# A change to a kernel

A Trainium2 kernel in raw Bass. Each change is traced through the code before it is run; then its result is given, and at the end why.

## The inputs

From the reference program:

~~~python
kernel_name = 'mk_gps_d1_gnn_r8_1d8c5e'
~~~

The reference program's inputs, by name, type and shape:

~~~text
x: float32 [2500, 1024]
src: int32 [42500]
dst: int32 [42500]
edge_weight: float32 [42500]
L0_gnn_W: float32 [1024, 1024]
L0_mix_Wq: float32 [1024, 1024]
L0_mix_bq: float32 [1024]
L0_mix_Wk: float32 [1024, 1024]
L0_mix_bk: float32 [1024]
L0_mix_Wv: float32 [1024, 1024]
L0_mix_bv: float32 [1024]
L0_mix_weights: float32 [16, 64, 64]
L0_ffn_w_gate: float32 [512, 1024]
L0_ffn_w_up: float32 [512, 1024]
L0_ffn_w_down: float32 [1024, 512]
~~~

## The kernel

This version passes the check below. Parts that the changes do not touch are left out, as marked.

~~~python
import numpy as np
import concourse.bass as bass
from concourse import mybir
F32 = mybir.dt.float32
F32R = mybir.dt.float32r
BF16 = mybir.dt.bfloat16
I32 = mybir.dt.int32
U32 = mybir.dt.uint32
ALU = mybir.AluOpType
ACT = mybir.ActivationFunctionType
AX = mybir.AxisListType
P = 128
NODES = 2500
EDGES = 42500
D = 1024
KT = D // P
INNER = 512
HEADS = 16
HD = D // HEADS
ROWS = 125
TILES = NODES // ROWS
GT = 4
GN = GT * ROWS
GROUPS = TILES // GT
LN_EPS = 1e-5
QUANT_EPS = 1e-5
ROUND = 1.5 * 2.0 ** 23
A_PITCH = 2560
CH_BLOCK = 8
PAIRS = CH_BLOCK // 2
FULL = EDGES // P
TAIL = EDGES - FULL * P
AHEAD = 2
PER_IT = 4
ITERS = 2 * GROUPS
BLOCKS = AHEAD + PER_IT * ITERS
CHUNKS = BLOCKS * CH_BLOCK
ROWS_C = CHUNKS + 2 * CH_BLOCK
assert CHUNKS * P >= EDGES
CT = ROWS_C // 4
SBUF_AT = 16640
SMALL_AT = SBUF_AT
KEYS_AT = SMALL_AT + 4096
W_AT = KEYS_AT + 5 * 4 * ROWS_C
S_AT = W_AT + 2 * 4 * KT * D
E_AT = S_AT + 4 * TILES * D
END_AT = 229368
def split_rows(eng, dst, src, sem):
    cut = 112
    eng.dma_start(dst[0:cut], src[0:cut]).then_inc(sem, 16)
    eng.dma_start(dst[cut:ROWS], src[cut:ROWS]).then_inc(sem, 16)
def layer_kernel(nc, x, src, dst, edge_weight, W, Wq, bq, Wk, bk, Wv, bv, mix_w, w_gate, w_up, w_down, out):
    A = nc.dram_tensor("A_dense", (A_PITCH, A_PITCH), F32).ap()
    key_d = nc.dram_tensor("key_rows", (ROWS_C, P), F32).ap()
    ew_d = nc.dram_tensor("weight_rows", (ROWS_C, P), F32).ap()
    xnT_d = nc.dram_tensor("xnT", (TILES, P, KT, ROWS), F32).ap()
    uT_d = nc.dram_tensor("uT", (2, P, KT, NODES), F32).ap()
    z_d = nc.dram_tensor("z", (NODES, D), F32).ap()
    r_d = nc.dram_tensor("r", (NODES, D), F32).ap()
    wT_d = nc.dram_tensor("ternary", (12, P, D), BF16).ap()
    cursor = {}
    def zone(label, at, end):
        cursor[label] = at
        def put(name, shape, dt=F32):
            size = 2 if dt == BF16 else 4
            here = cursor[label]
            cursor[label] = here + (int(np.prod(shape[1:])) * size + 31) // 32 * 32
            assert cursor[label] <= end, (name, cursor[label], end)
            return nc.alloc_sbuf_tensor_at(name, shape, dt, offset=here)
        return put
# ... lines 71 to 84 left out
    norms = small("norms", [P, 8, 2])
    w_slot = small("w_slot", [P, 2, CH_BLOCK])
    to_dummy = small("to_dummy", [P, 2, CH_BLOCK])
    cell_slot = small("cell_slot", [P, 2, CH_BLOCK], U32)
    wabs = small("wabs", [P, 12])
    wsum = small("wsum", [P, 3])
# ... lines 91 to 94 left out
    u_back = small("u_back", [P, TILES])
    h_sc = small("h_sc", [P, 2, 4])
    keys = zone("keys", KEYS_AT, W_AT)
    key = keys("key", [P, ROWS_C])
    ew = keys("ew", [P, ROWS_C])
    away = keys("away", [P, ROWS_C])
    wtot = keys("wtot", [P, ROWS_C])
    dup = keys("dup", [P, ROWS_C])
    late_keys = zone("late_keys", KEYS_AT + 4 * ROWS_C, W_AT)
    s_all = late_keys("s_all", [P, TILES, HEADS])
    assert cursor["late_keys"] <= KEYS_AT + 2 * 4 * ROWS_C
    wz = zone("W", W_AT, S_AT)
    WH = wz("WH", [P, KT, D], F32R)
    WL = wz("WL", [P, KT, D], F32R)
    w1 = zone("W1", W_AT, S_AT)
    XT = w1("XT", [P, 2, KT, ROWS])
    iedge = w1("iedge", [P, 2, ROWS_C], I32)
    kT_sb = w1("kT_sb", [P, 8, P])
    X = zone("S1", S_AT, E_AT)("X", [P, TILES, D])
    s2 = zone("S2", S_AT, E_AT)
    xgH = s2("xgH", [P, 2, KT, GN], F32R)
    xgL = s2("xgL", [P, 2, KT, GN], F32R)
    xg = s2("xg", [P, GT, KT, ROWS])
    S = zone("S3", S_AT, E_AT)("S", [P, TILES, D])
    e1 = zone("E1", E_AT, END_AT)
    wst = e1("wst", [P, 2, D])
    keyrow = e1("keyrow", [P, 2, CH_BLOCK * P])
    ewrow = e1("ewrow", [P, 2, CH_BLOCK * P])
    junk = e1("junk", [P, 2, 7, P], BF16)
    bdH = e1("bdH", [P, KT, P], F32R)
    bdL = e1("bdL", [P, KT, P], F32R)
    at = cursor["E1"]
    XN = zone("E1a", at, END_AT)("XN", [P, 2, D])
    e1b = zone("E1b", at, END_AT)
    qH = e1b("qH", [P, 2, GN], F32R)
    qL = e1b("qL", [P, 2, GN], F32R)
    usb = e1b("usb", [P, 2, GN])
    zeros = e1b("zeros", [P, A_PITCH // 4])
# ... lines 133 to 149 left out
    SH = w3("SH", [P, 2, D], F32R)
    SL = w3("SL", [P, 2, D], F32R)
# ... lines 152 to 156 left out
    AH = [e3(f"AH{i}", [P, GN], F32R) for i in range(2)]
    AL = [e3(f"AL{i}", [P, GN], F32R) for i in range(2)]
# ... lines 159 to 166 left out
    PS = nc.alloc_psum_tensor("PS", [P, 8, 512], F32)
    PS16 = PS[:, :, :].bitcast(BF16)
    def two_banks(slot):
        return PS[:, 2 * slot:2 * slot + 2, :].rearrange("p b n -> p (b n)")
    def by_block(ap):
        return ap.rearrange("p (k n) -> p k n", k=KT)
    def sem(name):
        return nc.alloc_semaphore(name)
    def sems(name, n=2):
        return [sem(f"{name}{i}") for i in range(n)]
    HALF = TILES // 2
    Q_BLOCKS = ITERS * KT // 2
    ZX_END = 32 * (HALF + 1)
# ... lines 180 to 182 left out
    s_bd = sem("s_bd")
    s_ev0 = sem("s_ev0")
    s_tr0 = sem("s_tr0")
    s_bias = sem("s_bias")
# ... lines 187 to 215 left out
    s_key = sem("s_key")
    s_kout = sem("s_kout")
    s_lo5 = sems("s_lo5", 2)
    s_mm = sems("s_mm", 2)
# ... lines 220 to 228 left out
    s_rout = sem("s_rout")
    s_row = sems("s_row", 2)
    s_rq = sems("s_rq", 2)
    s_rq16 = sems("s_rq16", 2)
# ... lines 233 to 250 left out
    s_vc = sem("s_vc")
    s_w2h = sem("s_w2h")
    s_w2l = sem("s_w2l")
    s_wT = sem("s_wT")
    s_wh = sems("s_wh", 2)
    s_wl = sems("s_wl", 2)
    s_wst = sems("s_wst", 2)
    s_wtr = sems("s_wtr", 2)
    s_x = sems("s_x", GROUPS)
    s_xev = sems("s_xev", 2)
    s_xg = sem("s_xg")
    s_xgh = sem("s_xgh")
    s_xgl = sem("s_xgl")
    s_xn = sems("s_xn", 2)
    s_xout = sems("s_xout", 2)
    s_xt = sems("s_xt", 2)
    s_xth = sems("s_xth", 2)
    s_xtl = sems("s_xtl", 2)
    s_xtr = sems("s_xtr", 2)
    s_z = sems("s_z", 2)
    s_zin = sem("s_zin")
    s_zx = sems("s_zx", 2)
    def product3(o, lh, ll, rh, rl, start, stop):
        nc.tensor.matmul(o, lh, rl, start=start, stop=False)
        nc.tensor.matmul(o, ll, rh, start=False, stop=False)
        return nc.tensor.matmul(o, lh, rh, start=False, stop=stop)
    def edge_pair(dve, pair, uses, block_slot, i):
        slot = i % 2
        row, wrow = (b[:, block_slot, 2 * i * P:(2 * i + 2) * P] for b in (keyrow, ewrow))
        dve.wait_ge(s_pair[slot], uses)
        for c in range(2):
            col = bass.ds(pair * 2 + c, 1)
            nc.vector.scalar_tensor_tensor(junk[:, slot, 2 * c:2 * c + 2, :].rearrange("p a n -> p (a n)"), row,
                                           key[:, col], wrow, ALU.is_equal, ALU.mult, accum_out=wtot[:, col])
        nc.vector.scalar_tensor_tensor(junk[:, slot, 4, :], row[:, 0:P], key[:, bass.ds(pair * 2, 1)],
                                       earlier[:, 1, :], ALU.is_equal, ALU.mult,
                                       accum_out=dup[:, bass.ds(pair * 2, 1)])
        nc.vector.scalar_tensor_tensor(junk[:, slot, 5:7, :].rearrange("p a n -> p (a n)"), row,
                                       key[:, bass.ds(pair * 2 + 1, 1)],
                                       earlier[:, :, :].rearrange("p a n -> p (a n)"), ALU.is_equal, ALU.mult,
                                       accum_out=dup[:, bass.ds(pair * 2 + 1, 1)]).then_inc(s_pair[slot], 1)
    def edge_flags(dve, b):
        for k in range(2):
            dve.wait_ge(s_pair[k], (b + 1) * (PAIRS // 2))
        cols = bass.ds(b * CH_BLOCK, CH_BLOCK)
        nc.vector.tensor_scalar(dup[:, cols], dup[:, cols], 1.0, None, ALU.min).then_inc(s_flags, 1)
    def wait_stage4(eng):
        for i in range(2):
            eng.wait_ge(s_zx[i], 32 * (HALF + 1))
            eng.wait_ge(s_xt[i], 16 * (TILES + 1))
            eng.wait_ge(s_xth[i], TILES + 1 - i)
            eng.wait_ge(s_xtl[i], TILES + 1 - i)
            eng.wait_ge(s_mm[i], TILES)
            eng.wait_ge(s_xout[i], HALF * 16 + 32 * HALF)
            eng.wait_ge(s_fout[i], 16 * 6)
    block_cm = nc.Block()
    block = block_cm.__enter__()
    @block.sync
    def _(sp):
        for i, v in enumerate((src, dst)):
            sp.dma_start(iedge[:, i, 0:FULL], v[0:FULL * P].rearrange("(p c) -> p c", p=P)).then_inc(s_edges, 16)
            sp.dma_start(iedge[0:TAIL, i, FULL:FULL + 1],
                         v[FULL * P:EDGES].rearrange("(p c) -> p c", c=1)).then_inc(s_edges, 16)
        sp.wait_ge(s_fill, 4)
        sp.dma_start(ew[:, 0:FULL], edge_weight[0:FULL * P].rearrange("(p c) -> p c", p=P)).then_inc(s_ew, 16)
        sp.dma_start(ew[0:TAIL, FULL:FULL + 1],
                     edge_weight[FULL * P:EDGES].rearrange("(p c) -> p c", c=1)).then_inc(s_ew, 16)
        sp.wait_ge(s_fill, 1)
        mw = mix_w.rearrange("(j h) m d -> h m j d", h=2)
        for h in range(2):
            sp.dma_start(by_block(wst[:, 0, :])[h * HD:(h + 1) * HD, :, h * HD:(h + 1) * HD], mw[h]).then_inc(s_bd, 16)
        for g in range(GROUPS):
            split_rows(sp, X[:, g * GT:(g + 1) * GT, :],
                       x[g * GN:(g + 1) * GN, :].rearrange("(t r) d -> r t d", r=ROWS), s_x[g])
        with nc.allow_non_contiguous_dma(reason="two vectors of biases"):
            for i, v in enumerate((bq, bk)):
                sp.dma_start(bqk[:, i, :], v.rearrange("(j p) -> p j", p=P)).then_inc(s_bias, 16)
        sp.wait_ge(s_ev0, 3)
        for q, dram in ((0, key_d), (1, ew_d)):
            sp.dma_start(dram.rearrange("(b c) p -> c b p", c=CT), kT_sb[0:CT, 4 * q:4 * q + 4, :]).then_inc(s_kout, 16)
        sp.wait_ge(s_kout, 32)
        def load_key_rows(b, slot):
            for buf, dram in ((keyrow, key_d), (ewrow, ew_d)):
                sp.dma_start(buf[:, slot, :], dram[bass.ds(b * CH_BLOCK, CH_BLOCK), :].rearrange("(o c) p -> o (c p)", o=1)
                             .to_broadcast([P, CH_BLOCK * P])).then_inc(s_row[slot], 16)
        for b in range(AHEAD):
            load_key_rows(b, b)
        def load_row_block(w, j):
            sp.dma_start(wst[:, j % 2, :], w[j * P:(j + 1) * P, :]).then_inc(s_wst[j % 2], 16)
        sp.wait_ge(s_tr0, 1)
        for j in range(2):
            load_row_block(Wq, j)
        with sp.Fori(0, TILES // 2) as h:
            for i in range(2):
                sp.wait_ge(s_xev[i], h + 1)
                sp.dma_start(xnT_d[bass.ds(h * 2 + i, 1)].rearrange("o p k r -> (o p) (k r)"),
                             XT[:, i].rearrange("p k r -> p (k r)")).then_inc(s_xout[i], 16)
        for i in range(2):
            sp.wait_ge(s_xout[i], 16 * TILES // 2)
        def load_group(g):
            sp.dma_start(xg[:, :, :, :].rearrange("p t k r -> p t (k r)"),
                         xnT_d[bass.ds(g * GT, GT)].rearrange("t p k r -> p t (k r)")).then_inc(s_xg, 16)
        load_group(0)
        for hl in (s_xgh, s_xgl):
            sp.wait_ge(hl, GT)
        load_group(1)
        for b in range(AHEAD):
            for k in range(2):
                sp.wait_ge(s_pair[k], (b + 1) * (PAIRS // 2))
            load_key_rows(b + AHEAD, b)
        def stage2_group(mat, g, rows=None):
            it = g + mat * GROUPS
            for j in range(KT):
                if rows is not None:
                    sp.wait_ge(s_wtr[j % 2], rows * (KT // 2) + j // 2 + 1)
                    load_row_block((Wq, Wk, W)[rows + (j + 2) // KT], (j + 2) % KT)
                if j:
                    out_u(mat, it, g, j - 1)
                elif isinstance(g, int) and g == 0:
                    if mat:
                        out_u(mat - 1, it - 1, GROUPS - 1, KT - 1)
                else:
                    out_u(mat, it - 1, g - 1, KT - 1)
                if j == 4:
                    for hl in (s_xgh, s_xgl):
                        sp.wait_ge(hl, it * GT + 2 * GT)
                    load_group((g + 2) % GROUPS)
                if j % 2:
                    b = it * PER_IT + AHEAD + j // 2
                    for k in range(2):
                        sp.wait_ge(s_pair[k], (b + 1) * (PAIRS // 2))
                    load_key_rows(b + AHEAD, (j // 2) % 2)
        def out_u(mat, it, g, j):
            sp.wait_ge(s_uev[j % 2], it * (KT // 2) + j // 2 + 1)
            sp.dma_start(uT_d[mat, :, j, bass.ds(g * GN, GN)], usb[:, j % 2, :]).then_inc(s_uout[j % 2], 16)
        def load_tile(t, i):
            sp.dma_start(xt[:, i].rearrange("p k r -> p (k r)"),
                         xnT_d[bass.ds(t, 1)].rearrange("o p k r -> (o p) (k r)")).then_inc(s_xt[i], 16)
        def load_units(u, slot):
            for m in range(2):
                sp.dma_start(uu[:, slot, :, m, :], uT_d[m, :, bass.ds((u % GT) * 2, 2), bass.ds((u // GT) % GROUPS * GN, GN)]
                             ).then_inc(s_ut[slot], 16)
        stage2_group(0, 0, rows=0)
        with sp.Fori(1, GROUPS - 1) as g:
            stage2_group(0, g)
        stage2_group(0, GROUPS - 1, rows=1)
        stage2_group(1, 0)
        with sp.Fori(1, GROUPS) as g:
            stage2_group(1, g)
        out_u(1, ITERS - 1, GROUPS - 1, KT - 1)
        for k in range(KT):
            if k >= 2:
                sp.wait_ge(s_w2h, k - 1)
                sp.wait_ge(s_w2l, k - 1)
                load_row_block(W, k)
            if k == 1:
                for i in range(2):
                    sp.wait_ge(s_uout[i], Q_BLOCKS * 16)
                    sp.wait_ge(s_u[i], Q_BLOCKS)
                    sp.wait_ge(s_sq[i], Q_BLOCKS)
                    sp.wait_ge(s_row[i], 32 * (BLOCKS // 2 + 1))
                    sp.wait_ge(s_pair[i], BLOCKS * PAIRS // 2)
                for i in range(2):
                    sp.wait_ge(s_Azero[i], 8 * A_PITCH // P)
                for i in range(2):
                    load_tile(i, i)
                for i in range(2):
                    load_units(i, i)
        with sp.Fori(0, TILES // 2) as h:
            for i in range(2):
# ... lines 421 to 428 left out
        for j in range(KT):
            if j >= 2:
                sp.wait_ge(s_wtr[j % 2], KT + j // 2)
            sp.dma_start(wst[:, j % 2, :], Wv[j * P:(j + 1) * P, :]).then_inc(s_wst[j % 2], 16)
            if j == 1:
                sp.dma_start(bvb[:, :], bv.rearrange("(o n) -> o n", o=1).to_broadcast([P, D])).then_inc(s_bv, 16)
        for i in range(2):
            sp.wait_ge(s_wtr[i], KT + KT // 2)
            sp.wait_ge(s_ut[i], 32 * (HALF + 1))
            sp.wait_ge(s_s[i], TILES)
        def load_x(t, i):
            split_rows(sp, zx[:, i, :], x[bass.ds(t * ROWS, ROWS), :], s_zx[i])
        def load_rows(n):
            f, a = divmod(n % 12, 4)
            if f < 2:
                rows = (w_gate, w_up)[f][a * P:(a + 1) * P, :]
                sp.dma_start(fwb[:, n % 2, :], rows).then_inc(s_fw[n % 2], 16)
            else:
                rows = w_down[2 * a * P:2 * (a + 1) * P, :].rearrange("(b p) n -> p b n", p=P)
                sp.dma_start(fwb[:, n % 2, :].rearrange("p (b n) -> p b n", b=2), rows).then_inc(s_fw[n % 2], 16)
        for i in range(2):
            load_x(i, i)
            load_rows(i)
        def stage4_tile(h, i, chunk):
            t = h * 2 + i
            nxt = (t + 2) % TILES
            sp.wait_ge(s_xth[i], h + HALF + 1)
            sp.wait_ge(s_xtl[i], h + HALF + 1)
            load_tile(nxt, i)
            if chunk is None and isinstance(h, int) and t < 6:
                for a in range(2):
                    sp.wait_ge(s_fabs, 2 * t + a + 1)
                    load_rows(2 * t + a + 2)
            if chunk is not None:
                if chunk + 2 < 12:
                    sp.wait_ge(s_fq16[i], chunk // 2 + 1)
                    load_rows(12 + chunk + 2)
                sp.wait_ge(s_fT[i], chunk // 2 + 1)
                sp.dma_start(wT_d[chunk], fTb[:, i, :]).then_inc(s_fout[i], 16)
            sp.wait_ge(s_z[i], h + 1)
            split_rows(sp, z_d[bass.ds(t * ROWS, ROWS), :], zx[:, i, :], s_xout[i])
            sp.wait_ge(s_xout[i], HALF * 16 + h * 32 + 32)
            load_x(nxt, i)
        for h in range(3):
            for i in range(2):
                stage4_tile(h, i, None)
        for h in range(3, 9):
            for i in range(2):
                stage4_tile(h, i, 2 * (h - 3) + i)
        for h in range(9, HALF):
            for i in range(2):
                stage4_tile(h, i, None)
        wait_stage4(sp)
        for i in range(2):
            sp.wait_ge(s_sc[i], 16 * CHUNKS // 2)
        def load_A(s, g, i):
            sp.dma_start(Araw[:, i, :], A[bass.ds(s * ROWS, P), bass.ds(g * GN, GN)]).then_inc(s_Ar[i], 16)
# ... lines 486 to 498 left out
        def load_r(t, i):
            split_rows(sp, rt[:, i, :], r_d[bass.ds(t * ROWS, ROWS), :], s_zx[i])
# ... lines 501 to 512 left out
    def _(pool):
        pool.memset(wst[:, 0, :], 0.0).then_inc(s_fill, 1)
        pool.memset(ew[:, :], 0.0).then_inc(s_fill, 1)
        for t in (key, away):
            pool.iota(t[:, :], [[0, ROWS_C // 2], [1, 2]], base=A_PITCH - 2, channel_multiplier=A_PITCH,
                      allow_small_or_imprecise_dtypes=True).then_inc(s_fill, 1)
        pool.memset(ident[:, :], 0.0).then_inc(s_const, 1)
        pool.memset(earlier[:, :, :], 1.0).then_inc(s_const, 1)
        pool.memset(eps[:, :], LN_EPS).then_inc(s_const, 1)
        pool.memset(neg_round[:, :], -ROUND).then_inc(s_const, 1)
        pool.wait_ge(s_const, 4)
        pool.affine_select(out=ident[:, :], in_=ident[:, :], compare_op=ALU.not_equal, fill=1.0, base=0,
                           pattern=[[-1, P]], channel_multiplier=1).then_inc(s_const, 1)
        pool.affine_select(out=earlier[:, 1, :], in_=earlier[:, 1, :], compare_op=ALU.is_gt, fill=0.0, base=0,
                           pattern=[[-1, P]], channel_multiplier=1).then_inc(s_const, 1)
        pool.wait_ge(s_const, 6)
        pool.tensor_copy(ident16[:, :], ident[:, :]).then_inc(s_const, 1)
        for i in range(2):
            pool.wait_ge(s_xout[i], 16 * HALF)
        pool.memset(zeros[:, :], 0.0).then_inc(s_const, 1)
        pool.wait_ge(s_const, 8)
        for i in range(A_PITCH // P):
            if i >= 2:
                pool.wait_ge(s_Azero[i % 2], 16 * (i // 2))
            if i >= 4:
                pool.wait_ge(s_sq[i % 2], (i - 4) // 2 + 1)
            pool.dma_start(A[i * P:(i + 1) * P, :].rearrange("p (r c) -> p r c", r=4),
                           zeros[:, None, :].to_broadcast([P, 4, A_PITCH // 4])).then_inc(s_Azero[i % 2], 16)
        for i in range(2):
            pool.wait_ge(s_Azero[i], 8 * A_PITCH // P)
        cells = A.rearrange("a (b o) -> (a b) o", o=1)
        with pool.Fori(0, BLOCKS // 2) as h:
            for i in range(2):
                b = h * 2 + i
                cols = bass.ds(b * CH_BLOCK, CH_BLOCK)
                pool.wait_ge(s_flags, b + 1)
                pool.tensor_tensor(to_dummy[:, i, :], away[:, cols], dup[:, cols], ALU.mult).then_inc(s_slot, 1)
# ... lines 550 to 556 left out
                for pr in range(PAIRS):
# ... lines 558 to 560 left out
                    for c in range(2):
                        col = 2 * pr + c
                        pool.indirect_dma_start(cells, bass.IndirectOffsetOnAxis(cell_slot[:, i, col:col + 1], 0),
                                                w_slot[:, i, col:col + 1], None,
                                                compute_op=ALU.add).then_inc(s_sc[c], 16)
        def load_z(g):
            split_rows(pool, zr[:, :, :], z_d[bass.ds(g * GN, GN), :].rearrange("(t r) d -> r t d", r=ROWS), s_zin)
        def store_r(g):
            split_rows(pool, r_d[bass.ds(g * GN, GN), :].rearrange("(t r) d -> r t d", r=ROWS), zr[:, :, :], s_rout)
# ... lines 570 to 577 left out
            pool.wait_ge(s_c5, g * GT + GT)
            pool.sem_inc(s_go, 1)
            load_z(g + 1)
        for d in range(GT):
            pool.wait_ge(s_r[d], GROUPS)
        store_r(GROUPS - 1)
        pool.wait_ge(s_rout, 32 * GROUPS)
    @block.scalar
    def _(act):
        act.wait_ge(s_tr0, 1)
        nc.scalar.activation(bdH[:, :, :], by_block(two_banks(0)), ACT.Copy).then_inc(s_ev0, 1)
        for q in range(2):
            act.wait_ge(s_tr0, q + 2)
            nc.scalar.activation(kT_sb[0:CT, 4 * q:4 * q + 4, :], PS[0:CT, 4 + q, :].rearrange("p (b n) -> p b n", b=4),
                                 ACT.Copy).then_inc(s_ev0, 1)
        act.wait_ge(s_const, 4)
        for g in range(GROUPS):
            cols = slice(g * GT, (g + 1) * GT)
            act.wait_ge(s_st, g * GT + GT)
            nc.scalar.activation(std[0:ROWS, cols], mv[0:ROWS, cols, 1], ACT.Sqrt, bias=eps[0:ROWS, :]).then_inc(s_std, 1)
            for t in range(g * GT, (g + 1) * GT):
                i = t % 2
                act.wait_ge(s_xtr[i], t // 2 + 1)
                if t >= 2:
                    act.wait_ge(s_xout[i], t // 2 * 16)
                nc.scalar.activation(XT[:, i], by_block(two_banks(i))[:, :, 0:ROWS], ACT.Copy).then_inc(s_xev[i], 1)
        def high_of_group_tile(n_group, t):
            nc.scalar.activation(xgH[:, bass.ds(n_group % 2, 1), :, t * ROWS:(t + 1) * ROWS]
                                 .rearrange("p o k r -> p (o k) r"), xg[:, t], ACT.Copy).then_inc(s_xgh, 1)
        act.wait_ge(s_xg, 16)
        for t in range(GT):
            high_of_group_tile(0, t)
        act.wait_ge(s_bias, 32)
        act.wait_ge(s_kout, 32)
        def high_of_rows(mat, j):
            act.wait_ge(s_wtr[j % 2], mat * (KT // 2) + j // 2 + 1)
            nc.scalar.activation(WH[:, :, j * P:(j + 1) * P], by_block(two_banks(j % 2)), ACT.Copy).then_inc(s_wh[j % 2], 1)
        def evacuate_u(it, j):
            m = it * (KT // 2) + j // 2
            act.wait_ge(s_u[j % 2], m + 1)
            act.wait_ge(s_uout[j % 2], m * 16)
            nc.scalar.activation(usb[:, j % 2, :], PS[:, 6 + j % 2, 0:GN], ACT.Copy).then_inc(s_uev[j % 2], 1)
        def stage2_group(mat, g, own=False, ahead=False):
            it = g + mat * GROUPS
            if own:
                for j in range(2):
                    high_of_rows(mat, j)
            for j in range(KT):
                m = it * (KT // 2) + j // 2
                act.wait_ge(s_q[j % 2], m + 1)
                act.wait_ge(s_u[j % 2], m)
                bias = bqk[:, mat, j:j + 1]
                nc.scalar.activation(qH[:, j % 2, :], PS[:, 4 + j % 2, 0:GN], ACT.Identity, bias=bias)
                nc.scalar.activation(squares[:, j % 2, :], PS[:, 4 + j % 2, 0:GN], ACT.Square, bias=bias,
                                     accum_out=ssq[:, bass.ds(it * KT + j, 1)]).then_inc(s_sq[j % 2], 1)
                if own and j + 2 < KT:
                    high_of_rows(mat, j + 2)
                if ahead:
                    high_of_rows(mat + 1, j)
                if j:
                    evacuate_u(it, j - 1)
                elif not own:
                    evacuate_u(it - 1, KT - 1)
                if j == 0:
                    act.wait_ge(s_xg, it * 16 + 32)
                if j < GT:
                    high_of_group_tile(it + 1, j)
        stage2_group(0, 0, own=True)
        with act.Fori(1, GROUPS - 1) as g:
            stage2_group(0, g)
        stage2_group(0, GROUPS - 1, ahead=True)
        stage2_group(1, 0)
        with act.Fori(1, GROUPS) as g:
            stage2_group(1, g)
        evacuate_u(ITERS - 1, KT - 1)
        def high_of_tile(i, m):
            act.wait_ge(s_xt[i], m * 16 + 16)
            act.wait_ge(s_mm[i], m)
            nc.scalar.activation(xtH[i][:, :, :], xt[:, i], ACT.Copy).then_inc(s_xth[i], 1)
        for k in range(KT):
            act.wait_ge(s_wst[k % 2], 16 * (KT + k // 2 + 1))
            nc.scalar.activation(WH[:, k, :], wst[:, k % 2, :], ACT.Copy).then_inc(s_w2h, 1)
            if k == 0:
                high_of_tile(0, 0)
# ... lines 662 to 667 left out
        with act.Fori(0, HALF) as h:
            for i in range(2):
# ... lines 670 to 677 left out
                nc.scalar.activation(S[0:ROWS, bass.ds(h * 2 + i, 1), :].rearrange("p o n -> p (o n)"),
                                     two_banks(i)[0:ROWS], ACT.Copy).then_inc(s_supev[i], 1)
        for j in range(KT):
            act.wait_ge(s_wtr[j % 2], KT + j // 2 + 1)
            nc.scalar.activation(WH[:, :, j * P:(j + 1) * P], by_block(two_banks(2 + j % 2)), ACT.Copy).then_inc(s_wh[j % 2], 1)
        with act.Fori(0, 3) as h:
            for i in range(2):
# ... lines 685 to 689 left out
        with act.Fori(3, 9) as h:
            for i in range(2):
# ... lines 692 to 696 left out
                act.wait_ge(s_fout[i], (h - 3) * 16)
                nc.scalar.activation(fTb[:, i, :], PS16[:, 6 + i, :], ACT.Copy).then_inc(s_fT[i], 1)
        for i in range(2):
            high_of_tile(1 - i, 9 + HALF + i)
        def high_of_sources(s, i, m):
            act.wait_ge(s_Ar[i], m * 16 + 16)
            act.wait_ge(s_pe5[i], m)
            nc.scalar.activation(AH[i][0:ROWS, :], Araw[0:ROWS, i, :], ACT.Copy)
            nc.scalar.activation(SH[0:ROWS, i, :], S[0:ROWS, bass.ds(s, 1), :].rearrange("p o n -> p (o n)"),
                                 ACT.Copy).then_inc(s_hi5[i], 1)
        def high_of_pair(g, h):
            for i in range(2):
                high_of_sources(h * 2 + i, i, g * HALF + h)
        def deviation(g):
            act.wait_ge(s_rmv, g + 1)
            nc.scalar.activation(std[0:ROWS, 0:GT], group_mv[0:ROWS, :, 1], ACT.Sqrt, bias=eps[0:ROWS, :]).then_inc(s_std, 1)
        def integers(g, d):
            act.wait_ge(s_rq[d % 2], g * (GT // 2) + d // 2 + 1)
            nc.scalar.activation(rq16[0:ROWS, bass.ds(g * GT + d, 1), :].rearrange("p o n -> p (o n)"),
                                 rc[0:ROWS, d % 2, :], ACT.Identity, bias=neg_round[0:ROWS, :]).then_inc(s_rq16[d % 2], 1)
# ... lines 717 to 730 left out
        def transposed_x(i, m):
            act.wait_ge(s_rtr[i], m + 1)
            act.wait_ge(s_q[i], Q_BLOCKS + m)
            nc.scalar.activation(rqT[:, i, :, 0:ROWS], by_block(PS16[:, 6, :])[:, :, 0:ROWS], ACT.Copy).then_inc(s_rqT[i], 1)
        def silu_gate(t, i, m):
            act.wait_ge(s_q[i], Q_BLOCKS + m + 1)
            act.wait_ge(s_h[i], m)
            nc.scalar.activation(gate[0:ROWS, i, :], PS[0:ROWS, 2 * i, :], ACT.Silu,
                                 scale=g_back[0:ROWS, bass.ds(t, 1)]).then_inc(s_gate[i], 1)
# ... lines 740 to 743 left out
        with act.Fori(0, HALF) as h:
            for i in range(2):
# ... lines 746 to 752 left out
                nc.scalar.activation(hqT[:, i, :, 0:ROWS],
                                     PS16[:, 7, 0:512].rearrange("p (k n) -> p k n", k=4)[:, :, 0:ROWS],
                                     ACT.Copy).then_inc(s_xev[i], 1)
                transposed_x(i, h + 1)
    @block.vector
    def _(dve):
# ... lines 759 to 769 left out
        nc.vector.tensor_tensor(away[:, :], away[:, :], key[:, :], ALU.subtract).then_inc(s_key, 1)
        dve.wait_ge(s_ev0, 1)
        nc.vector.tensor_tensor(bdL[:, :, :], by_block(two_banks(0)), bdH[:, :, :].bitcast(F32),
                                ALU.subtract).then_inc(s_key, 1)
        dve.wait_ge(s_pad, 5)
# ... lines 775 to 794 left out
        dve.wait_ge(s_ew, 32)
        for b in range(AHEAD):
            dve.wait_ge(s_row[b], 32)
            for i in range(PAIRS):
                edge_pair(dve, b * PAIRS + i, b * (PAIRS // 2) + i // 2, b, i)
            edge_flags(dve, b)
        def low_of_group_tile(n_group, t, n):
            dve.wait_ge(s_xgh, n)
            cols = (bass.ds(n_group % 2, 1), slice(None), slice(t * ROWS, (t + 1) * ROWS))
            nc.vector.tensor_tensor(xgL[(slice(None),) + cols].rearrange("p o k r -> p (o k) r"), xg[:, t],
                                    xgH[(slice(None),) + cols].rearrange("p o k r -> p (o k) r").bitcast(F32),
                                    ALU.subtract).then_inc(s_xgl, 1)
        for t in range(GT):
            low_of_group_tile(0, t, t + 1)
        def low_of_rows(mat, j):
            dve.wait_ge(s_wh[j % 2], mat * (KT // 2) + j // 2 + 1)
            cols = slice(j * P, (j + 1) * P)
            nc.vector.tensor_tensor(WL[:, :, cols], by_block(two_banks(j % 2)), WH[:, :, cols].bitcast(F32),
                                    ALU.subtract).then_inc(s_wl[j % 2], 1)
        def stage2_group(mat, g, own=False, ahead=False):
            it = g + mat * GROUPS
            if own:
                for j in range(2):
                    low_of_rows(mat, j)
            for j in range(KT):
                m = it * (KT // 2) + j // 2
                dve.wait_ge(s_sq[j % 2], m + 1)
                nc.vector.scalar_tensor_tensor(qL[:, j % 2, :], PS[:, 4 + j % 2, 0:GN], bqk[:, mat, j:j + 1],
                                               qH[:, j % 2, :].bitcast(F32), ALU.add,
                                               ALU.subtract).then_inc(s_ql[j % 2], 1)
                if own and j + 2 < KT:
                    low_of_rows(mat, j + 2)
                if ahead:
                    low_of_rows(mat + 1, j)
                if j < GT:
                    low_of_group_tile(it + 1, j, it * GT + GT + j + 1)
                b = it * PER_IT + AHEAD + j // 2
                if j % 2 == 0:
                    dve.wait_ge(s_row[(j // 2) % 2], (it * (PER_IT // 2) + AHEAD // 2 + j // 4 + 1) * 32)
                for i in range(2):
                    edge_pair(dve, b * PAIRS + (j % 2) * 2 + i, b * (PAIRS // 2) + j % 2, (j // 2) % 2, (j % 2) * 2 + i)
                if j % 2:
                    edge_flags(dve, b)
        stage2_group(0, 0, own=True)
        with dve.Fori(1, GROUPS - 1) as g:
            stage2_group(0, g)
        stage2_group(0, GROUPS - 1, ahead=True)
        stage2_group(1, 0)
        with dve.Fori(1, GROUPS) as g:
            stage2_group(1, g)
        for i in range(2):
            dve.wait_ge(s_sq[i], ITERS * KT // 2)
        nc.vector.tensor_reduce(norms[:, 0, :], ssq[:, :].rearrange("p (m n) -> p m n", m=2), AX.X, ALU.add).then_inc(s_norm, 1)
        def low_of_tile(i, m):
            dve.wait_ge(s_xth[i], m + 1)
            nc.vector.tensor_tensor(xtL[i][:, :, :], xt[:, i], xtH[i][:, :, :].bitcast(F32), ALU.subtract).then_inc(s_xtl[i], 1)
        for k in range(KT):
            dve.wait_ge(s_w2h, k + 1)
            nc.vector.tensor_tensor(WL[:, k, :], wst[:, k % 2, :], WH[:, k, :].bitcast(F32), ALU.subtract).then_inc(s_w2l, 1)
            if k == 0:
                low_of_tile(0, 0)
# ... lines 856 to 861 left out
        dve.wait_ge(s_norm, 7)
        nc.vector.tensor_scalar(norms[:, 5, :], norms[:, 4, :], HD ** -0.5, None, ALU.mult).then_inc(s_norm, 1)
        dve.wait_ge(s_norm, 8)
        nc.vector.tensor_tensor(norms[:, 6, 0:1], norms[:, 5, 0:1], norms[:, 5, 1:2], ALU.mult).then_inc(s_norm, 1)
# ... lines 866 to 884 left out
        for j in range(KT):
            dve.wait_ge(s_wh[j % 2], KT + j // 2 + 1)
            cols = slice(j * P, (j + 1) * P)
            nc.vector.tensor_tensor(WL[:, :, cols], by_block(two_banks(2 + j % 2)), WH[:, :, cols].bitcast(F32),
                                    ALU.subtract).then_inc(s_wl[j % 2], 1)
            if j == 1:
                dve.wait_ge(s_rs, 1)
        dve.wait_ge(s_bv, 16)
        def stage4_tile(h, i):
            t = h * 2 + i
            v = two_banks(i)[0:ROWS]
            v_heads = v.rearrange("p (h n) -> p h n", h=HEADS)
            dve.wait_ge(s_mm[i], h + HALF + 1)
            nc.vector.tensor_tensor(v, v, bvb[0:ROWS, :], ALU.add).then_inc(s_vc, 1)
            for step, sums in enumerate((s_all, rs_all)):
                dve.wait_ge(s_vc, t * 3 + 1 + step)
                nc.vector.tensor_tensor(v_heads, v_heads, sums[0:ROWS, bass.ds(t, 1), :].rearrange("p o n -> p (o n)")[:, :, None]
                                        .to_broadcast([ROWS, HEADS, HD]), ALU.mult).then_inc(s_vc, 1)
            dve.wait_ge(s_vc, t * 3 + 3)
            dve.wait_ge(s_zx[i], h * 32 + 32)
# ... lines 905 to 931 left out
        def low_of_sources(s, i, m):
            dve.wait_ge(s_hi5[i], m + 1)
            nc.vector.tensor_tensor(AL[i][0:ROWS, :], Araw[0:ROWS, i, :], AH[i][0:ROWS, :].bitcast(F32), ALU.subtract)
            nc.vector.tensor_tensor(SL[0:ROWS, i, :], S[0:ROWS, bass.ds(s, 1), :].rearrange("p o n -> p (o n)"),
                                    SH[0:ROWS, i, :].bitcast(F32), ALU.subtract).then_inc(s_lo5[i], 1)
        def low_of_pair(g, h):
            for i in range(2):
                low_of_sources(h * 2 + i, i, g * HALF + h)
        def add_z(g):
            dve.wait_ge(s_zin, g * 32 + 32)
            for d in range(GT):
                if d < GT - 1:
                    dve.wait_ge(s_acc[d], g + 1)
                else:
                    dve.wait_ge(s_pe5[1], g * HALF + HALF)
                nc.vector.tensor_tensor(zr[0:ROWS, d, :], two_banks(d)[0:ROWS], zr[0:ROWS, d, :], ALU.add).then_inc(s_r[d], 1)
        def row_stats(g):
            for d in range(GT):
                dve.wait_ge(s_r[d], g + 1)
                for c in range(2):
                    nc.vector.bn_stats(stats[0:ROWS, d, c, :], zr[0:ROWS, d, c * 512:(c + 1) * 512]).then_inc(s_rst, 1)
            dve.wait_ge(s_rst, g * 8 + 8)
            dve.sem_inc(s_go2, 1)
            for d in range(GT):
                last = nc.vector.bn_aggr(group_mv[0:ROWS, d, :], stats[0:ROWS, d, :, :].rearrange("p c n -> p (c n)"))
            last.then_inc(s_rmv, 1)
        def inverse_deviation(g):
            dve.wait_ge(s_std, g + GROUPS + 1)
            nc.vector.reciprocal(rstd[0:ROWS, 0:GT], std[0:ROWS, 0:GT]).then_inc(s_rstd, 1)
            dve.wait_ge(s_rstd, g + GROUPS + 1)
# ... lines 962 to 998 left out
        nc.vector.tensor_scalar(u_back[0:ROWS, :], x_back[0:ROWS, :], wq_sc[0:ROWS, 1, 2:3], None, ALU.mult)
        nc.vector.tensor_scalar(g_back[0:ROWS, :], x_back[0:ROWS, :], wq_sc[0:ROWS, 0, 2:3], None, ALU.mult).then_inc(s_fb, 1)
        dve.wait_ge(s_fb, 1)
        with dve.Fori(0, HALF) as h:
# ... lines 1003 to 1027 left out
    def _(pe):
        def transposes(slot, rows):
            for k in range(KT):
                last = nc.tensor.transpose(by_block(two_banks(slot))[:, k, :], rows[:, k * P:(k + 1) * P], ident[:, :])
            return last
        pe.wait_ge(s_const, 6)
        pe.wait_ge(s_bd, 32)
        transposes(0, wst[:, 0, :]).then_inc(s_tr0, 1)
        pe.wait_ge(s_key, 2)
        pe.wait_ge(s_ew, 32)
# ... lines 1038 to 1042 left out
        with pe.Fori(0, TILES // 2) as h:
            for i in range(2):
                pe.wait_ge(s_xn[i], h + 1)
                pe.wait_ge(s_xev[i], h)
                transposes(i, XN[:, i, :]).then_inc(s_xtr[i], 1)
        for i in range(2):
            pe.wait_ge(s_xev[i], TILES // 2)
        pe.wait_ge(s_ev0, 3)
        def transpose_rows(mat, j):
            m = mat * (KT // 2) + j // 2
            pe.wait_ge(s_wst[j % 2], m * 16 + 16)
            pe.wait_ge(s_wh[j % 2], m)
            pe.wait_ge(s_wl[j % 2], m)
            transposes(j % 2, wst[:, j % 2, :]).then_inc(s_wtr[j % 2], 1)
        def maps(it, j):
            m = it * (KT // 2) + j // 2
            pe.wait_ge(s_ql[j % 2], m + 1)
            pe.wait_ge(s_uev[j % 2], m)
            product3(PS[:, 6 + j % 2, 0:GN], bdH[:, j, :], bdL[:, j, :], qH[:, j % 2, :], qL[:, j % 2, :],
                     True, True).then_inc(s_u[j % 2], 1)
        def stage2_group(mat, g, own=False, ahead=False):
            it = g + mat * GROUPS
            if own:
                for j in range(2):
                    transpose_rows(mat, j)
            pe.wait_ge(s_xgl, it * GT + GT)
            for j in range(KT):
                m = it * (KT // 2) + j // 2
                if own or mat and isinstance(g, int) and g == 0:
                    pe.wait_ge(s_wl[j % 2], mat * (KT // 2) + j // 2 + 1)
                pe.wait_ge(s_sq[j % 2], m)
                pe.wait_ge(s_ql[j % 2], m)
                cols = slice(j * P, (j + 1) * P)
                for k in range(KT):
                    rh, rl = (b[:, bass.ds(it % 2, 1), k, :].rearrange("p o n -> p (o n)") for b in (xgH, xgL))
                    last = product3(PS[:, 4 + j % 2, 0:GN], WH[:, k, cols], WL[:, k, cols], rh, rl,
                                    k == 0, k == KT - 1)
                last.then_inc(s_q[j % 2], 1)
                if own and j + 2 < KT:
                    transpose_rows(mat, j + 2)
                if ahead:
                    transpose_rows(mat + 1, j)
                if j:
                    maps(it, j - 1)
                elif not own:
                    maps(it - 1, KT - 1)
        stage2_group(0, 0, own=True)
# ... lines 1090 to 1098 left out
        nc.tensor.matmul(PS[:, 7, 0:2], earlier[:, 0, :], norms[:, 0, :], start=True, stop=True).then_inc(s_norm, 1)
        def tile_products(i, ready=None, half_ready=None):
            order = [(k, c) for k in range(KT) for c in range(2)]
            if half_ready:
# ... lines 1103 to 1113 left out
        def map_sums(i, u):
            for jj in range(2):
                pe.wait_ge(s_phi[jj], u + 1)
                pe.wait_ge(s_scp[jj], u)
                for d in range(GT):
                    last = nc.tensor.matmul(PS[0:ROWS, 4 + jj, 2 * d:2 * d + 2], uu[:, i, jj, 0, d * ROWS:(d + 1) * ROWS],
                                            sel[:, :], start=True, stop=True)
                last.then_inc(s_s[jj], 1)
# ... lines 1122 to 1131 left out
        def transpose_rows_v(j):
            pe.wait_ge(s_wst[j % 2], (KT + KT // 2 + j // 2) * 16 + 16)
            pe.wait_ge(s_wl[j % 2], KT + j // 2)
            transposes(2 + j % 2, wst[:, j % 2, :]).then_inc(s_wtr[j % 2], 1)
        def rows_of_half(c):
            for j in range(4 * c + 2 if c else 0, 4 * c + 6 if not c else KT):
                transpose_rows_v(j)
            for k in range(2):
                pe.wait_ge(s_wl[k], KT + 2 * c + 2)
# ... lines 1141 to 1196 left out
        def transpose_x(t, i, m):
            if i == 0:
                pe.wait_ge(s_rqT[1], m)
            else:
                pe.wait_ge(s_rqT[0], m + 1)
            for k in range(KT):
                last = nc.tensor.transpose(PS16[:, 6, k * P:k * P + ROWS],
                                           rq16[0:ROWS, bass.ds(t, 1), k * P:(k + 1) * P].rearrange("p o n -> p (o n)"),
                                           ident16[0:ROWS, 0:ROWS])
            last.then_inc(s_rtr[i], 1)
        def down_blocks(c, k):
            return wT[:, 2, 2 * c:2 * c + 2, :].rearrange("p a (b n) -> p (a b) n", b=2)[:, :, k * P:(k + 1) * P]
        def gate_up(i, m):
            pe.wait_ge(s_rqT[i], m + 1)
            pe.wait_ge(s_h[i], m)
            for c in range(2):
                for k in range(KT):
                    last = nc.tensor.matmul(PS[0:ROWS, 2 * i + c, :], rqT[:, i, k, 0:ROWS], wT[:, c, :, k * P:(k + 1) * P],
                                            start=k == 0, stop=k == KT - 1)
            last.then_inc(s_q[i], 1)
# ... lines 1217 to 1221 left out
        with pe.Fori(0, HALF) as h:
            for i in range(2):
                gate_up(1 - i, h + i)
                pe.wait_ge(s_hq16[i], h + 1)
                if i == 0:
                    pe.wait_ge(s_xev[1], HALF + h)
                else:
                    pe.wait_ge(s_xev[0], HALF + h + 1)
                for k in range(INNER // P):
                    last = nc.tensor.transpose(PS16[:, 7, k * P:k * P + ROWS], hq16[0:ROWS, i, k * P:(k + 1) * P],
                                               ident16[0:ROWS, 0:ROWS])
                last.then_inc(s_xtr[i], 1)
                pe.wait_ge(s_xev[i], HALF + h + 1)
                if i == 0:
                    pe.wait_ge(s_z[1], HALF + h)
# ... lines 1237 to 1245 left out
_INS = ['x', 'src', 'dst', 'edge_weight', 'L0_gnn_W', 'L0_mix_Wq', 'L0_mix_bq', 'L0_mix_Wk', 'L0_mix_bk',
        'L0_mix_Wv', 'L0_mix_bv', 'L0_mix_weights', 'L0_ffn_w_gate', 'L0_ffn_w_up', 'L0_ffn_w_down']
def kernel(**inputs):
# ... lines 1249 to 1252 left out
    for name in _INS:
        a = np.ascontiguousarray(inputs[name])
        arrays["in_" + name] = a
        args.append(nc.dram_tensor("in_" + name, a.shape, mybir.dt.from_np(a.dtype), kind="ExternalInput").ap())
    args.append(nc.dram_tensor("out_r", (NODES, D), F32, kind="ExternalOutput").ap())
# ... lines 1258 to 1261 left out
~~~

## The check

Each version is built for the chip and then run in the instruction-level simulator with its race detector on. The run must end, and the outputs must be finite and agree with the reference within bounds. A version can fail by a data race, a semaphore race, a deadlock, NaN or inf, wrong values, a read of memory that it has not written, or a refusal by the build. The simulator fills memory that was never written with NaN and refuses most reads of bytes that still belong to an earlier tile. The race detector takes semaphore waits and drains, with what follows from them, as order. Queue order serves between TensorE's matmuls and transposes, except in the row-tile case below; on another engine it does not order a compute instruction's write after an earlier compute instruction's read, whatever the distance. It also counts as data races, when nothing orders them, two engines on one PSUM bank and 32-partition quadrant, reads included; two matmuls from different row tiles of one tiling mode into one bank and quadrant; and two Pool instructions in which different Q7 cores both read or both write the same 16 partitions, the cores being counted from each operand's start partition. A wait on an engine's compute instruction covers its earlier compute instructions. Most reads of SBUF or PSUM bytes last written under another tensor's name are refused, padding included.

## Change 1, to the kernel above

~~~diff
--- before.py
+++ after.py
@@ -107,14 +107,14 @@
     WH = wz("WH", [P, KT, D], F32R)
     WL = wz("WL", [P, KT, D], F32R)
     w1 = zone("W1", W_AT, S_AT)
-    XT = w1("XT", [P, 2, KT, ROWS])
+    XT = w1("XT", [P, GT, KT, ROWS])
     iedge = w1("iedge", [P, 2, ROWS_C], I32)
     kT_sb = w1("kT_sb", [P, 8, P])
     X = zone("S1", S_AT, E_AT)("X", [P, TILES, D])
     s2 = zone("S2", S_AT, E_AT)
+    xg = s2("xg", [P, GT, KT, ROWS])
     xgH = s2("xgH", [P, 2, KT, GN], F32R)
     xgL = s2("xgL", [P, 2, KT, GN], F32R)
-    xg = s2("xg", [P, GT, KT, ROWS])
     S = zone("S3", S_AT, E_AT)("S", [P, TILES, D])
     e1 = zone("E1", E_AT, END_AT)
     wst = e1("wst", [P, 2, D])
@@ -263,6 +263,7 @@
     s_xgl = sem("s_xgl")
     s_xn = sems("s_xn", 2)
     s_xout = sems("s_xout", 2)
+    s_xTout = sems("s_xTout", GT)
     s_xt = sems("s_xt", 2)
     s_xth = sems("s_xth", 2)
     s_xtl = sems("s_xtl", 2)
@@ -301,8 +302,14 @@
             eng.wait_ge(s_xth[i], TILES + 1 - i)
             eng.wait_ge(s_xtl[i], TILES + 1 - i)
             eng.wait_ge(s_mm[i], TILES)
-            eng.wait_ge(s_xout[i], HALF * 16 + 32 * HALF)
+            eng.wait_ge(s_xout[i], 32 * HALF)
             eng.wait_ge(s_fout[i], 16 * 6)
+    def load_key_rows(eng, b, slot):
+        for buf, dram in ((keyrow, key_d), (ewrow, ew_d)):
+            eng.dma_start(buf[:, slot, :], dram[bass.ds(b * CH_BLOCK, CH_BLOCK), :].rearrange("(o c) p -> o (c p)", o=1)
+                         .to_broadcast([P, CH_BLOCK * P])).then_inc(s_row[slot], 16)
+    def load_row_block(eng, w, j):
+        eng.dma_start(wst[:, j % 2, :], w[j * P:(j + 1) * P, :]).then_inc(s_wst[j % 2], 16)
     block_cm = nc.Block()
     block = block_cm.__enter__()
     @block.sync
@@ -325,45 +332,31 @@
         with nc.allow_non_contiguous_dma(reason="two vectors of biases"):
             for i, v in enumerate((bq, bk)):
                 sp.dma_start(bqk[:, i, :], v.rearrange("(j p) -> p j", p=P)).then_inc(s_bias, 16)
-        sp.wait_ge(s_ev0, 3)
-        for q, dram in ((0, key_d), (1, ew_d)):
-            sp.dma_start(dram.rearrange("(b c) p -> c b p", c=CT), kT_sb[0:CT, 4 * q:4 * q + 4, :]).then_inc(s_kout, 16)
-        sp.wait_ge(s_kout, 32)
-        def load_key_rows(b, slot):
-            for buf, dram in ((keyrow, key_d), (ewrow, ew_d)):
-                sp.dma_start(buf[:, slot, :], dram[bass.ds(b * CH_BLOCK, CH_BLOCK), :].rearrange("(o c) p -> o (c p)", o=1)
-                             .to_broadcast([P, CH_BLOCK * P])).then_inc(s_row[slot], 16)
-        for b in range(AHEAD):
-            load_key_rows(b, b)
-        def load_row_block(w, j):
-            sp.dma_start(wst[:, j % 2, :], w[j * P:(j + 1) * P, :]).then_inc(s_wst[j % 2], 16)
         sp.wait_ge(s_tr0, 1)
         for j in range(2):
-            load_row_block(Wq, j)
-        with sp.Fori(0, TILES // 2) as h:
-            for i in range(2):
-                sp.wait_ge(s_xev[i], h + 1)
-                sp.dma_start(xnT_d[bass.ds(h * 2 + i, 1)].rearrange("o p k r -> (o p) (k r)"),
-                             XT[:, i].rearrange("p k r -> p (k r)")).then_inc(s_xout[i], 16)
-        for i in range(2):
-            sp.wait_ge(s_xout[i], 16 * TILES // 2)
+            load_row_block(sp, Wq, j)
         def load_group(g):
             sp.dma_start(xg[:, :, :, :].rearrange("p t k r -> p t (k r)"),
                          xnT_d[bass.ds(g * GT, GT)].rearrange("t p k r -> p t (k r)")).then_inc(s_xg, 16)
-        load_group(0)
+        for t in range(TILES):
+            sp.wait_ge(s_xev[t % 2], t // 2 + 1)
+            sp.dma_start(xnT_d[t].rearrange("p k r -> p (k r)"), XT[:, t % GT].rearrange("p k r -> p (k r)")).then_inc(s_xTout[t % GT], 16)
+            if t == 2 * GT - 1:
+                for i in range(GT):
+                    sp.wait_ge(s_xTout[i], 16)
+                load_group(0)
+        for i in range(GT):
+            sp.wait_ge(s_xTout[i], 16 * GROUPS)
         for hl in (s_xgh, s_xgl):
             sp.wait_ge(hl, GT)
         load_group(1)
         for b in range(AHEAD):
             for k in range(2):
                 sp.wait_ge(s_pair[k], (b + 1) * (PAIRS // 2))
-            load_key_rows(b + AHEAD, b)
-        def stage2_group(mat, g, rows=None):
+            load_key_rows(sp, b + AHEAD, b)
+        def stage2_group(mat, g):
             it = g + mat * GROUPS
             for j in range(KT):
-                if rows is not None:
-                    sp.wait_ge(s_wtr[j % 2], rows * (KT // 2) + j // 2 + 1)
-                    load_row_block((Wq, Wk, W)[rows + (j + 2) // KT], (j + 2) % KT)
                 if j:
                     out_u(mat, it, g, j - 1)
                 elif isinstance(g, int) and g == 0:
@@ -379,7 +372,7 @@
                     b = it * PER_IT + AHEAD + j // 2
                     for k in range(2):
                         sp.wait_ge(s_pair[k], (b + 1) * (PAIRS // 2))
-                    load_key_rows(b + AHEAD, (j // 2) % 2)
+                    load_key_rows(sp, b + AHEAD, (j // 2) % 2)
         def out_u(mat, it, g, j):
             sp.wait_ge(s_uev[j % 2], it * (KT // 2) + j // 2 + 1)
             sp.dma_start(uT_d[mat, :, j, bass.ds(g * GN, GN)], usb[:, j % 2, :]).then_inc(s_uout[j % 2], 16)
@@ -390,19 +383,16 @@
             for m in range(2):
                 sp.dma_start(uu[:, slot, :, m, :], uT_d[m, :, bass.ds((u % GT) * 2, 2), bass.ds((u // GT) % GROUPS * GN, GN)]
                              ).then_inc(s_ut[slot], 16)
-        stage2_group(0, 0, rows=0)
-        with sp.Fori(1, GROUPS - 1) as g:
-            stage2_group(0, g)
-        stage2_group(0, GROUPS - 1, rows=1)
-        stage2_group(1, 0)
-        with sp.Fori(1, GROUPS) as g:
-            stage2_group(1, g)
+        for mat in range(2):
+            stage2_group(mat, 0)
+            with sp.Fori(1, GROUPS) as g:
+                stage2_group(mat, g)
         out_u(1, ITERS - 1, GROUPS - 1, KT - 1)
         for k in range(KT):
             if k >= 2:
                 sp.wait_ge(s_w2h, k - 1)
                 sp.wait_ge(s_w2l, k - 1)
-                load_row_block(W, k)
+                load_row_block(sp, W, k)
             if k == 1:
                 for i in range(2):
                     sp.wait_ge(s_uout[i], Q_BLOCKS * 16)
@@ -467,7 +457,7 @@
                 sp.dma_start(wT_d[chunk], fTb[:, i, :]).then_inc(s_fout[i], 16)
             sp.wait_ge(s_z[i], h + 1)
             split_rows(sp, z_d[bass.ds(t * ROWS, ROWS), :], zx[:, i, :], s_xout[i])
-            sp.wait_ge(s_xout[i], HALF * 16 + h * 32 + 32)
+            sp.wait_ge(s_xout[i], h * 32 + 32)
             load_x(nxt, i)
         for h in range(3):
             for i in range(2):
@@ -527,8 +517,14 @@
                            pattern=[[-1, P]], channel_multiplier=1).then_inc(s_const, 1)
         pool.wait_ge(s_const, 6)
         pool.tensor_copy(ident16[:, :], ident[:, :]).then_inc(s_const, 1)
-        for i in range(2):
-            pool.wait_ge(s_xout[i], 16 * HALF)
+        pool.wait_ge(s_ev0, 3)
+        for q, dram in ((0, key_d), (1, ew_d)):
+            pool.dma_start(dram.rearrange("(b c) p -> c b p", c=CT), kT_sb[0:CT, 4 * q:4 * q + 4, :]).then_inc(s_kout, 16)
+        pool.wait_ge(s_kout, 32)
+        for b in range(AHEAD):
+            load_key_rows(pool, b, b)
+        for i in range(GT):
+            pool.wait_ge(s_xTout[i], 16 * GROUPS)
         pool.memset(zeros[:, :], 0.0).then_inc(s_const, 1)
         pool.wait_ge(s_const, 8)
         for i in range(A_PITCH // P):
@@ -598,9 +594,9 @@
             for t in range(g * GT, (g + 1) * GT):
                 i = t % 2
                 act.wait_ge(s_xtr[i], t // 2 + 1)
-                if t >= 2:
-                    act.wait_ge(s_xout[i], t // 2 * 16)
-                nc.scalar.activation(XT[:, i], by_block(two_banks(i))[:, :, 0:ROWS], ACT.Copy).then_inc(s_xev[i], 1)
+                if g:
+                    act.wait_ge(s_xTout[t % GT], g * 16)
+                nc.scalar.activation(XT[:, t % GT], by_block(two_banks(i))[:, :, 0:ROWS], ACT.Copy).then_inc(s_xev[i], 1)
         def high_of_group_tile(n_group, t):
             nc.scalar.activation(xgH[:, bass.ds(n_group % 2, 1), :, t * ROWS:(t + 1) * ROWS]
                                  .rearrange("p o k r -> p (o k) r"), xg[:, t], ACT.Copy).then_inc(s_xgh, 1)
@@ -612,6 +608,7 @@
         def high_of_rows(mat, j):
             act.wait_ge(s_wtr[j % 2], mat * (KT // 2) + j // 2 + 1)
             nc.scalar.activation(WH[:, :, j * P:(j + 1) * P], by_block(two_banks(j % 2)), ACT.Copy).then_inc(s_wh[j % 2], 1)
+            load_row_block(act, (Wq, Wk, W)[mat + (j + 2) // KT], (j + 2) % KT)
         def evacuate_u(it, j):
             m = it * (KT // 2) + j // 2
             act.wait_ge(s_u[j % 2], m + 1)
~~~

### Trace

1. The hunks in order.
 - XT grows from 2 to 4 slots in zone W1. xg moves from the end of zone S2 to its start, so xgH and xgL shift up.
 - A new `s_xTout` list of 4 semaphores is added.
 - The stage 4 thresholds on `s_xout` lose `HALF * 16`.
 - `load_key_rows` and `load_row_block` become shared helpers that take an engine.
 - The sync queue loses the `s_ev0`/`s_kout` waits, the key stores and the first key-row loads.
 - Its XT store loop is unrolled, and `load_group(0)` is issued at t = 7.
 - The weight-row loads leave its stage 2.
 - Pool takes the key stores and first key-row loads, and waits on `s_xTout`.
 - ACT writes XT by `t % GT` after `s_xTout`, and issues weight-row loads in `high_of_rows`.

2. Layout.
 - GROUPS = 5, ITERS = 10, BLOCKS = 42, CHUNKS = 336, ROWS_C = 352.
 - One XT slot is 8·125·4 = 4000 bytes, so XT takes W_AT+0..16000. iedge is 2816 bytes, to 18816, and kT_sb is 4096 bytes, to 22912. The zone holds 65536 bytes.
 - In S2, xg is 0..16000, xgH 16000..48000 and xgL 48000..80000, against 81920. Both fit.

3. Does `load_group(0)` at t = 7 overwrite X too early?
 - xg covers the first 16000 bytes of S, which are X tiles 0 to 3 (4096 bytes each).
 - By t = 7 the sync queue has met `s_xev` for tiles 0 to 7. Each evacuation follows `s_xtr`, which follows `s_xn`, which PE waits for before transposing XN.
 - The normalising lines are partly left out, but tile t's XN cannot exist before its X rows were read. `s_xn` leads through PE and ACT to the load. Tiles 0 to 3 are finished.

4. Does that load read xnT_d rows that have landed?
 - It reads xnT_d[0:4], and `s_xTout[i]` ≥ 16 is waited for all four i. By then tile i+4's store is also issued on semaphore i, so could its early engine increments fill the count?
 - ACT waits `s_xTout[t % GT]` ≥ 16 before evacuating tile 4 to 7, and the sync queue issues those stores only after that evacuation. The first 16 had therefore arrived before the second store began, and no mixture can meet the wait.

5. XT slot reuse: tile 4 waits for 16, tile 8 for 32, tile 16 for 64 on slot 0. The Trainium skill says the full 16 means all data landed, so the store of tile t−4 has read its slot before the overwrite.

6. xgH and xgL over X.
 - xgH covers the end of tile 3 and tiles 4 to 11. ACT writes it after its loop of 20 evacuations, each behind `s_xtr`, so every XN was made.
 - xgL on the Vector engine waits `s_xgh`, which carries the same order. Each is written under its own name before matmuls read it.

7. Which waits left with `load_group(0)`?
 - Before the change the sync queue ran `sp.wait_ge(s_xout[i], 16 * TILES // 2)` on both semaphores and only then `load_group(0)`. Hence ACT's `act.wait_ge(s_xg, 16)` also meant that all 20 XT stores had completed.
 - Now the load is issued at t = 7. The wait `s_xTout[i]` ≥ 16 · 5 = 80 stands after the loop, ahead of `load_group(1)` only.
 - The question is who orders the stores of tiles 16 to 19, which read XT, before WH takes over those bytes.

8. WH starts at W_AT, as XT does.
 - The first WH write is ACT's `high_of_rows(0, 0)`, to `WH[:, :, 0:128]`: bytes k·4096 to k·4096+512 for each k.
 - k = 0 covers 0..512, inside XT slot 0 (0..4000), which holds tile 16. k = 1 covers 4096..4608 in slot 1, k = 2 covers 8192..8704 in slot 2, and k = 3 covers 12288..12800 in slot 3.

9. ACT's waits before that write from its last `s_xTout` wait on, in order.
 - In the loop's last group (g = 4), `s_xTout[t % GT]` ≥ 64 proves the stores of tiles 0 to 15 only.
 - `s_xg` ≥ 16 is met by the t = 7 load.
 - `s_bias` ≥ 32 is unrelated.
 - `s_kout` ≥ 32 comes from Pool's key stores, which follow `s_ev0` ≥ 3 and come before Pool's own wait of 80.
 - `s_wtr[0]` ≥ 1 comes from PE's `transpose_rows(0, 0)`. PE there waits `s_xev[i]` ≥ 10 (ACT's evacuations, not the stores), `s_ev0` ≥ 3, and `s_wst[0]` ≥ 16 (a Wq load issued before the store loop).

10. None of these is downstream of `s_xTout` reaching 80.
 - The other waits that do follow 80 are Pool's before the zeros memset, and the sync queue's before `load_group(1)`, whose `s_xg` ≥ 32 ACT meets only inside `stage2_group` at j = 0, after `high_of_rows(0, 0)` and `(0, 1)`.
 - PE's wait on `s_xgl` comes after both first transposes anyway.
 - The DMA read of XT slot 0 for tile 16 and ACT's write of WH therefore have no path between them. The stores of tiles 17 to 19 stand likewise. This is a write after a DMA read with no order.

11. kT_sb against WH: ACT keeps `s_kout` ≥ 32, so the Pool stores have finished. iedge at its new place is read in the key preparation; the full readers are left out, but `s_ev0` ≥ 3 follows the transposes of key, built from those indices.

12. Weight-row loads on ACT.
 - `high_of_rows(0, j)` waits `s_wtr`, so PE has read `wst[:, j % 2]` before the load overwrites it.
 - j = 6, 7 fetch Wk 0 and 1; with mat = 1 they fetch W 0 and 1. Each slot has one load in flight, and the sync queue's W row 2 follows `s_w2h` ≥ 1 and `s_w2l` ≥ 1. The counts agree.

13. Key rows: Pool waits `s_kout` before reading key_d. The sync queue's later loads wait `s_pair`, which is behind `s_row` and hence behind Pool. No cycle appears: Pool waits `s_ev0`, which needs no key rows.

14. Stage 4's `s_xout` now counts only z stores: 32 per trip, ending at 320, matching `32 * HALF`. Other users of `s_xout` among left-out lines cannot be checked.

15. Weighing: steps 3 to 6, 11, 12 and 14 show no printed fault. Steps 7 to 10 give two accesses to W_AT bytes, the store of XT tiles 16 to 19 and ACT's first WH write, without an ordering wait. The lack of order holds on every schedule, and stage 2 begins with it. The forecast is a data race.

Verdict before the run: it fails with a data race (chance of passing: 5 in 100).

### Result

The version failed with a data race.

~~~text
RaceCondition: Single-core race (core 0)
WRITE(WH_80) without proper synchronization with prior op READ(XT_82) that updates s_xTout0 to 80, but this WRITE only waited on s_xTout0 >= 64. The prior op is SDMA packets on HWDGE queue of SP (qSPDynamicHW) engines 0,1,2,3,4,5,6,7,8,9,10,11,12,13,14,15 (#39 on engine 0).
Prior Instruction I-198 :  SP DMACopy wait:S[s_xev0]>=9 out=[dt.float32@xnT_set+2048000:[[1000, 128], [1, 1000]]] in=[dt.float32@XT_82_set:[[4000, 128], [1, 1000]]] queue=qSPDynamicHW mode=Copy oob_is_err=True cce_op=AluOpType.bypass single_packet=False ant_dge_precooked=True  update:S[s_xTout0]+=16
Current Instruction I-1527 : ACT Activation wait:S[s_wtr0]>=1 out=[dt.float32r@WH_80_set:[[8192, 128], [1024, 8], [1, 128]]] in=[dt.float32@PS_set:[[4096, 128], [1, 1024]], 0, 1, 0] func=ActivationFunctionType.Copy  update:S[s_wh0]++1
~~~

## Why change 1 failed

Another version passed the same check. Against the failing version:

~~~diff
--- before.py
+++ after.py
@@ -341,6 +341,10 @@
         for t in range(TILES):
             sp.wait_ge(s_xev[t % 2], t // 2 + 1)
             sp.dma_start(xnT_d[t].rearrange("p k r -> p (k r)"), XT[:, t % GT].rearrange("p k r -> p (k r)")).then_inc(s_xTout[t % GT], 16)
+            if t == GT - 1:
+                sp.wait_ge(s_kout, 32)
+                for b in range(AHEAD):
+                    load_key_rows(sp, b, b)
             if t == 2 * GT - 1:
                 for i in range(GT):
                     sp.wait_ge(s_xTout[i], 16)
@@ -517,12 +521,6 @@
                            pattern=[[-1, P]], channel_multiplier=1).then_inc(s_const, 1)
         pool.wait_ge(s_const, 6)
         pool.tensor_copy(ident16[:, :], ident[:, :]).then_inc(s_const, 1)
-        pool.wait_ge(s_ev0, 3)
-        for q, dram in ((0, key_d), (1, ew_d)):
-            pool.dma_start(dram.rearrange("(b c) p -> c b p", c=CT), kT_sb[0:CT, 4 * q:4 * q + 4, :]).then_inc(s_kout, 16)
-        pool.wait_ge(s_kout, 32)
-        for b in range(AHEAD):
-            load_key_rows(pool, b, b)
         for i in range(GT):
             pool.wait_ge(s_xTout[i], 16 * GROUPS)
         pool.memset(zeros[:, :], 0.0).then_inc(s_const, 1)
@@ -586,6 +584,9 @@
             act.wait_ge(s_tr0, q + 2)
             nc.scalar.activation(kT_sb[0:CT, 4 * q:4 * q + 4, :], PS[0:CT, 4 + q, :].rearrange("p (b n) -> p b n", b=4),
                                  ACT.Copy).then_inc(s_ev0, 1)
+        act.wait_ge(s_ev0, 3)
+        for q, dram in ((0, key_d), (1, ew_d)):
+            act.dma_start(dram.rearrange("(b c) p -> c b p", c=CT), kT_sb[0:CT, 4 * q:4 * q + 4, :]).then_inc(s_kout, 16)
         act.wait_ge(s_const, 4)
         for g in range(GROUPS):
             cols = slice(g * GT, (g + 1) * GT)
@@ -605,6 +606,8 @@
             high_of_group_tile(0, t)
         act.wait_ge(s_bias, 32)
         act.wait_ge(s_kout, 32)
+        for i in range(GT):
+            act.wait_ge(s_xTout[i], 16 * GROUPS)
         def high_of_rows(mat, j):
             act.wait_ge(s_wtr[j % 2], mat * (KT // 2) + j // 2 + 1)
             nc.scalar.activation(WH[:, :, j * P:(j + 1) * P], by_block(two_banks(j % 2)), ACT.Copy).then_inc(s_wh[j % 2], 1)
~~~

ACT's first write of `WH` lands on bytes that a DMA store may still be reading. `WH` and `XT` both start at `W_AT`. The message's prior op, I-198, stores tile 16: offset 2048000 / (128 · 1000) = 16, read from slot 16 % 4 = 0, raising `s_xTout0` to 16 · 5 = 80. I-1527 is `high_of_rows(0, 0)`, waiting on `s_wtr0` ≥ 1. ACT's strongest earlier wait there is `act.wait_ge(s_xTout[t % GT], g * 16)` at g = 4, which is 64.

In the kernel before the change, `load_group(0)` stood behind `sp.wait_ge(s_xout[i], 16 * TILES // 2)`, so `act.wait_ge(s_xg, 16)` also proved every XT store done. The change issues that load at `t == 2 * GT - 1`. On the sync queue the wait for 80 then stands ahead of `load_group(1)` only, and ACT has no path to it before its first `WH` write.

The repair adds `act.wait_ge(s_xTout[i], 16 * GROUPS)` for all four slots before `high_of_rows`. This cures the hazard: each full count means the stores have finished reading.

The deciding rule, that only waits and drains, with what follows from them, order such accesses, comes from the check; the message names the wait that fell short. The Trainium skill's architecture overview calls unsynced concurrent access to the same memory a real hazard, so a chip could store `WH` bytes into `xnT_d` (not run).

The trace in hindsight. The forecast was right. Steps 7 to 10 decided it: step 7 asked which order left with the early `load_group(0)`, step 8 put the first `WH` columns on all four XT slots, and step 9 found only "≥ 64" on ACT, the number the message prints. Recounted: slot 0 spans 0..4000, and `WH` pieces start at 0, 4096, 8192 and 12288; the final count is 80. The run shows the pair on slot 0; slots 1 to 3, with tiles 17 to 19, are likely the same and the message does not name them. Step 3 (normalising lines), step 11 (readers of `iedge`) and step 14 (other users of `s_xout`) rested partly on left-out lines; the passing version leaves these parts as they are.

To carry over. When a load is issued earlier than the full wait that used to precede it, list what its completion semaphore proved for other engines, especially that a buffer sharing bytes under another name had been fully read, and find where each such order now stands.
